# A change to a kernel

A Trainium2 kernel in raw Bass. Each change is traced through the code before it is run; then its result is given, and at the end why.

## The inputs

From the reference program:

~~~python
kernel_name = 'mk_conv_preact_d4_conv_nchw16_29c659'
~~~

The reference program's inputs, by name, type and shape:

~~~text
x: float32 [1, 16, 2048, 2048]
L0_conv_weights: float32 [15, 16, 16]
L0_conv_bias: float32 [15]
L1_conv_weights: float32 [15, 16, 16]
L1_conv_bias: float32 [15]
L2_conv_weights: float32 [15, 16, 16]
L2_conv_bias: float32 [15]
L3_conv_weights: float32 [15, 16, 16]
L3_conv_bias: float32 [15]
~~~

## The kernel

This version passes the check below. Parts that the changes do not touch are left out, as marked.

~~~python
import itertools
from contextlib import ExitStack
import numpy as np
import concourse.bass as bass
from concourse import mybir
LAYERS = 4
CH = 16
BLK = 128
PAIR = 2 * CH
SUB = 4
RANGE = 64
WROWS = 2
WIDE = PAIR * WROWS
COLS = BLK // WIDE
CHUNKS = RANGE // WROWS
REGIONS = CHUNKS // COLS
BANK_REGIONS = 4
MARKS = 2
DATA = PAIR * SUB
EIGHT = 2 * DATA + MARKS * COLS
VW = RANGE // SUB // 2 * EIGHT
QUAD = 4
HALF_AT = 16
BY_STRIP = 2
V_SLOTS = 2 * QUAD
ROWS = 6 * CH
FEATS = 5 * CH
EPS = 1e-5
U_, V_, E_, B_, P_, Q_ = (slice(CH * k, CH * k + CH) for k in range(6))
(D_DIA, D_GAM, D_TRACE, D_RHO, D_TOTAL, R_DIA, SWAP, R_GAM, SAME, S_DIA, S_GAM, ALL_TRACE, R_RHO, S_RHO,
 ALL_TOTAL) = range(15)
def quads(n):
    nb = n // BLK
# ... lines 34 to 43 left out
        count = [len(plain[r]) for r in ranges]
        def left(xyz):
            x, y, z = xyz
            return (count[0] - x - y, count[1] - 3 + x, count[2] - z, count[3] - 6 + z + y)
# ... lines 48 to 52 left out
        for special, (r, use), (s, other) in ((tri[0], (2 * J, x), (2 * J + 1, 3 - x)),
                                              (rect, (2 * J, y), (2 * K + 1, 3 - y)),
                                              (tri[1], (2 * K, z), (2 * K + 1, 3 - z))):
# ... lines 56 to 65 left out
def pair_tiles(n):
    return [tile for group in quads(n)[0] for tile in group]
def quad_ranges(n):
    return [list(dict.fromkeys(piece[2] for tile in group for piece in tile)) for group in quads(n)[0]]
# ... lines 70 to 81 left out
    row = np.arange(RANGE)[:, None]
# ... lines 83 to 85 left out
        for lo, hi, r, J, half in tile:
# ... lines 87 to 99 left out
        for at, g, j, width in strip:
# ... lines 101 to 104 left out
def as_units(z):
    count, _, n = z.shape
    twos = z[:count - 1].reshape(count // 2, 2, BLK, n).transpose(0, 2, 1, 3)
    return np.ascontiguousarray(twos).reshape(count // 2, BLK, 2 * n), np.ascontiguousarray(z[count - 1, :, 0:n // 2])
def put_back(twos_out, half_out, diag_out, n):
    count = len(strips(n))
    o = np.zeros((count, BLK, n), np.float32)
    o[:count - 1] = twos_out.reshape(count // 2, BLK, 2, n).transpose(0, 2, 1, 3).reshape(count - 1, BLK, n)
    o[count - 1, :, 0:n // 2] = half_out
    o = o.reshape(count, SUB, 2, CH, n)
    upper = np.zeros((CH, n, n), np.float32)
    lower = np.zeros((CH, n, n), np.float32)
    for q, strip in enumerate(strips(n)):
        for at, g, j, width in strip:
            upper[:, SUB * g:SUB * g + SUB, j:j + width] = o[q, :, 0, :, at:at + width].transpose(1, 0, 2)
            lower[:, SUB * g:SUB * g + SUB, j:j + width] = o[q, :, 1, :, at:at + width].transpose(1, 0, 2)
    i = np.arange(n)
    res = np.where((i[:, None] > i[None])[None], lower.transpose(0, 2, 1), upper)
    res[:, i, i] = diag_out.transpose(1, 0, 2).reshape(CH, n)
    return res[None]
def constants(n):
    eye = np.eye
    part = np.arange(BLK)
    sub_of, half, chan_of = part // PAIR, part // CH % 2, part % CH
# ... lines 129 to 147 left out
    one = np.ones(BLK)
    pieces = {
        "ident": eye(BLK),
        "sub": (sub_of[:, None] == np.arange(SUB)).astype(np.float64),
        "v_sub": (v_sub[:, None] == np.arange(SUB)).astype(np.float64),
        "v_own": (part[:, None] % WROWS == np.arange(WROWS)).astype(np.float64),
        "pair": ((v_half * CH + v_chan)[:, None] == np.arange(PAIR)) / n,
# ... lines 155 to 172 left out
    where, at = {}, 0
# ... lines 174 to 176 left out
        where[name] = (v.shape[0], at, v.shape[1])
        at += v.shape[1]
    return blob, where
def build(nc, n, v, twos, half, dia, dia_pair, weights, biases, const_f32, twos_out, half_out, out_dia, where):
    F32 = mybir.dt.float32
    ALU, ACT, AX = mybir.AluOpType, mybir.ActivationFunctionType, mybir.AxisListType
    nb = n // BLK
    sums = n // 2 // PAIR
# ... lines 185 to 187 left out
    spans = quad_ranges(n)
    _, late_block, late_quads = quads(n)
# ... lines 190 to 194 left out
    BANK = min(512, n)
# ... lines 196 to 198 left out
    with ctx:
        def sb(name, shape, dt=F32):
            return ctx.enter_context(nc.sbuf_tensor(name, shape, dt))
        def sem(name):
            return ctx.enter_context(nc.semaphore(name))
        Z_OWN = 15
# ... lines 205 to 209 left out
        after = min(V_SLOTS * VW // n, 8) // 2
        TWOS = own_twos + after
# ... lines 212 to 219 left out
        def stores_of(d):
            return 3 if d == 0 else 2 if d < BY_STRIP else 1
        def stored(d, turn):
            return 16 * (turn if d >= BY_STRIP else turn - 1 + stores_of(d))
        def strip_buf(u, k):
            return home(u)[0] if units[u] == (half_strip,) else home(u)[0][:, k * n:(k + 1) * n]
        const = sb("const", [BLK, const_f32.shape[1]])
# ... lines 227 to 238 left out
        gram_own = sb("gram_own", [BLK, PAIR])
        dia_in = sb("dia_in", [BLK, nb, CH])
        dia_cov = sb("dia_cov", [FEATS, FEATS])
        bias_sb = sb("bias_sb", [1, LAYERS, 15])
        beta = sb("beta", [1, LAYERS])
        step_m = sb("step_m", [97, LAYERS, ROWS])
        step_mean = sb("step_mean", [97, LAYERS, ROWS])
        state = sb("state", [ROWS, FEATS + 1])
# ... lines 247 to 255 left out
        col = sb("col", [ROWS, 8])
# ... lines 257 to 260 left out
        k_all = rs[0:1, :, :].rearrange("p r f -> p (r f)")[:, 0:BLK]
        k_col = sb("k_col", [BLK, 1])
        ones = col_sum[0:1, :, :].rearrange("p b c -> p (b c)")
        wsize = LAYERS * 6 * ROWS
        place_size = 2 * wsize + 4 * LAYERS * CH
        early_size = place_size + LAYERS * 15 * CH + 2 * nb * FEATS + LAYERS * ROWS
        early_slots = -(-(early_size + sums * PAIR) // n)
        early_use = ring_own[:, Z_OWN - early_slots:, :].rearrange("p s w -> p (s w)")
        part_sum = ring_own[:, Z_OWN - 1, n // 2:n // 2 + sums * PAIR].rearrange("p (s c) -> p s c", c=PAIR)
        place_buf = early_use[0:CH, 0:place_size]
        at = place_size + LAYERS * 15 * CH
        wt = early_use[0:CH, place_size:at].rearrange("p (l k o) -> p l k o", l=LAYERS, k=15)
        dia2 = early_use[:, at:at + nb * FEATS].rearrange("p (b f) -> p b f", f=FEATS)
        dia2s = early_use[:, at + nb * FEATS:at + 2 * nb * FEATS].rearrange("p (b f) -> p b f", f=FEATS)
        brow = early_use[0:1, at + 2 * nb * FEATS:early_size].rearrange("p (l r) -> p l r", l=LAYERS)
        place = [place_buf[:, m * wsize:(m + 1) * wsize].rearrange("p (l r o) -> p l r o", l=LAYERS, r=6)
                 for m in range(2)]
        wtmp = place_buf[:, 2 * wsize:place_size].rearrange("p (k l o) -> p k l o", k=4, l=LAYERS)
        ps = ctx.enter_context(nc.psum_tensor("ps", [BLK, 8, 512], F32))
        def regions(q):
            half = ps[:, q % 2 * 4:q % 2 * 4 + 4, 0:BANK_REGIONS * (WIDE + MARKS)]
            return half.rearrange("p b (m w) -> p b m w", m=BANK_REGIONS)
        late = slice(late_block * per_block, (late_block + 1) * per_block)
        dia_acc = ps[0:FEATS, 0, 512 - FEATS:512]
        def c(name):
            rows, at, width = where[name]
            return const[0:rows, at:at + width]
# ... lines 288 to 294 left out
        def pairs_of(s):
            got = vbuf[:, s]
            return bass.AP(got.tensor, got.offset, [list(got.ap[0]), [SUB, PAIR], [EIGHT, RANGE // SUB // 2],
                                                    [DATA + MARKS * COLS, 2], [1, SUB]])
# ... lines 299 to 301 left out
        const_in, dia_loaded, weights_in = sem("const_in"), sem("dia_loaded"), sem("weights_in")
        dia_scaled, dia_multiplied, dia_cov_done = sem("dia_scaled"), sem("dia_multiplied"), sem("dia_cov_done")
        gram_done, summed, sum_added = sem("gram_done"), sem("summed"), sem("sum_added")
        gram_staged, gram_added, rows_added = sem("gram_staged"), sem("gram_added"), sem("rows_added")
        spread_early, spread_late = sem("spread_early"), sem("spread_late")
        rs_done, ones_done = sem("rs_done"), sem("ones_done")
        place_done, matrices_in, beta_done = sem("place_done"), sem("matrices_in"), sem("beta_done")
        pool_own, dve_own = sem("pool_own"), sem("dve_own")
        to_pe, from_pe = sem("to_pe"), sem("from_pe")
        f2_ready, f2_done, root_in, root_out = sem("f2_ready"), sem("f2_done"), sem("root_in"), sem("root_out")
# ... lines 312 to 317 left out
        def _(sp):
            def load(d):
                sp.dma_start(two_buf[d % TWOS], twos[d]).then_inc(z_in[d % TWOS], 16)
            for layer in range(LAYERS):
                sp.dma_start(wt[:, layer], weights[layer].rearrange("k c o -> c k o")).then_inc(weights_in, 16)
                sp.dma_start(bias_sb[:, layer], biases[layer].rearrange("(z k) -> z k", z=1)).then_inc(weights_in, 16)
            for t in range(0, len(tiles), 2):
                s = t % V_SLOTS
                if t >= V_SLOTS:
                    sp.wait_ge(gram_done, t - V_SLOTS + 2)
                    sp.wait_ge(summed, t - V_SLOTS + 2)
                sp.dma_start(early[:, s * VW:(s + 2) * VW], v[t // 2]).then_inc(v_in[s // 2], 16)
                if t == V_SLOTS - 2:
                    sp.dma_start(const[:, :], const_f32).then_inc(const_in, 16)
                    sp.dma_start(dia2[:, :, :], dia_pair).then_inc(dia_loaded, 16)
                    sp.dma_start(dia_in[:, :, :], dia).then_inc(dia_loaded, 16)
            sp.wait_ge(matrices_in, 16 * 13)
            sp.wait_ge(dia_cov_done, 1)
            for d in range(own_twos - 1):
                load(d)
            sp.dma_start(half_buf, half).then_inc(z_in[TWOS], 16)
            sp.wait_ge(gram_done, len(tiles))
            sp.wait_ge(summed, len(tiles))
            for d in range(own_twos, TWOS):
                load(d)
            sp.wait_ge(from_pe, 1)
            load(own_twos - 1)
            for d in range(TWOS, half_strip // 2):
                sp.wait_ge(z_out[d % TWOS], stored(d % TWOS, d // TWOS))
                load(d)
            for s in range(TWOS):
                sp.wait_ge(z_out[s], stored(s, len(range(s, half_strip // 2, TWOS))))
            sp.wait_ge(z_out[TWOS], 16)
            sp.wait_ge(dia_out, 16 * 4)
        @block.gpsimd
        def _(pool):
            own = [0]
            def link(ins):
                own[0] += 1
                ins.then_inc(pool_own, 1)
                pool.wait_ge(pool_own, own[0])
            def add_quad(q):
                got = stage[:, q % 2].rearrange("p (m e) w -> p m e w", e=2)
                total = gram_all[:, :, 0:WIDE].rearrange("p (m e) w -> p m e w", e=2)
                pool.wait_ge(gram_staged, q + 1)
                if q:
                    pool.wait_ge(rows_added, q)
                for k, r in enumerate(spans[q]):
                    rows = row_sum[:, r * REGIONS:(r + 1) * REGIONS].rearrange("p (m e) -> p m e", e=2)
                    for e in range(2):
                        last = nc.gpsimd.tensor_tensor(rows[:, :, e], rows[:, :, e],
                                                       got[:, :, e, k if e else WIDE + k], ALU.add)
                last.then_inc(rows_added, 1)
                if q == len(spans) - 1:
                    pool.wait_ge(rows_added, len(spans))
                    pool.wait_ge(matrices_in, 16 * 13)
                    nc.gpsimd.tensor_tensor(spread[:, late], row_sum[:, late].unsqueeze(2).to_broadcast([BLK, per_block, SUB]),
                                            c("v_sub").unsqueeze(1).to_broadcast([BLK, per_block, SUB]),
                                            ALU.mult).then_inc(spread_late, 1)
                if q:
                    pool.wait_ge(gram_added, q)
                for e in range(2):
                    at = MARKS if e else 0
                    last = nc.gpsimd.tensor_tensor(total[:, :, e], total[:, :, e], got[:, :, e, at:at + WIDE], ALU.add)
                last.then_inc(gram_added, 1)
            link(nc.gpsimd.memset(gram_all[:, :, :], 0.0))
            link(nc.gpsimd.memset(col_sum[:, :, :], 0.0))
            link(nc.gpsimd.memset(row_sum[:, :], 0.0))
            pool.wait_ge(weights_in, 16 * 2 * LAYERS)
            coefs, mean_coefs = place
            def w(k):
                return wt[:, :, k, :]
            def put(dst, a, b, op=ALU.add):
                link(nc.gpsimd.tensor_tensor(dst, a, b, op))
            def neg(dst, a):
                link(nc.gpsimd.tensor_scalar(dst, a, -1.0, None, ALU.mult))
            link(nc.gpsimd.memset(coefs, 0.0))
            link(nc.gpsimd.memset(mean_coefs, 0.0))
            UR, VR, ER, BR, PR, QR = range(6)
            for rb, (r, s_, d, on_u, on_v) in ((UR, (R_RHO, S_RHO, D_RHO, SAME, SWAP)),
                                               (VR, (R_GAM, S_GAM, D_GAM, SWAP, SAME))):
                put(coefs[:, :, rb, U_], w(r), w(on_u))
                put(coefs[:, :, rb, V_], w(s_), w(on_v))
                put(coefs[:, :, rb, B_], w(r), w(s_))
                put(coefs[:, :, rb, E_], coefs[:, :, rb, B_], w(d))
            tr, ts, td, tk = (wtmp[:, k] for k in range(4))
            for tmp, a, b in ((tr, R_RHO, R_GAM), (ts, S_RHO, S_GAM), (td, D_RHO, D_GAM)):
                put(tmp, w(a), w(b))
            link(nc.gpsimd.tensor_scalar(wtmp[:, 0:3], wtmp[:, 0:3], 1.0 / n, None, ALU.mult))
            link(nc.gpsimd.tensor_scalar(tk, w(ALL_TOTAL), 1.0 / n, None, ALU.mult))
            eb = coefs[:, :, ER]
            bb = coefs[:, :, BR]
            put(eb[:, :, U_], w(R_DIA), tr)
            put(eb[:, :, V_], w(S_DIA), ts)
            put(eb[:, :, B_], eb[:, :, U_], eb[:, :, V_])
            put(eb[:, :, E_], eb[:, :, B_], w(D_DIA))
            put(eb[:, :, E_], eb[:, :, E_], td)
            put(coefs[:, :, PR, P_], w(SAME), w(SWAP))
            put(coefs[:, :, QR, Q_], w(SAME), w(SWAP), ALU.subtract)
            both = coefs[:, :, PR, P_]
            put(eb[:, :, E_], eb[:, :, E_], both)
            neg(bb[:, :, U_], tr)
            neg(bb[:, :, V_], ts)
            put(bb[:, :, E_], bb[:, :, U_], bb[:, :, V_])
            put(bb[:, :, B_], bb[:, :, E_], both)
            put(bb[:, :, E_], bb[:, :, E_], td, ALU.subtract)
            link(nc.gpsimd.tensor_copy(mean_coefs, coefs))
            mb = mean_coefs
            def more(rb, cols, a, op=ALU.add):
                put(mb[:, :, rb, cols], mb[:, :, rb, cols], a, op)
            for rb, r, s_ in ((UR, R_RHO, S_RHO), (VR, R_GAM, S_GAM), (ER, R_DIA, S_DIA)):
                more(rb, U_, w(s_))
                more(rb, V_, w(r))
            for cols in (U_, V_, E_, B_):
                more(UR, cols, w(ALL_TOTAL))
                more(ER, cols, w(ALL_TRACE))
                more(ER, cols, tk)
                more(BR, cols, tk, ALU.subtract)
            more(UR, E_, w(D_TOTAL))
            more(ER, E_, w(D_TRACE))
            more(ER, U_, ts)
            more(ER, V_, tr)
            more(BR, U_, ts, ALU.subtract)
            more(BR, V_, tr, ALU.subtract)
            link(nc.gpsimd.tensor_scalar(td, w(D_TOTAL), 1.0 / n, None, ALU.mult))
            more(ER, E_, td)
            own[0] += 1
            nc.gpsimd.tensor_tensor(mb[:, :, BR, E_], mb[:, :, BR, E_], td, ALU.subtract).then_inc(pool_own, 1)
            pool.wait_ge(pool_own, own[0])
            nc.gpsimd.memset(col[:, 7:8], 0.0).then_inc(place_done, 1)
            for t, tile in enumerate(tiles):
                pool.wait_ge(summed, t + 1)
                if t:
                    pool.wait_ge(sum_added, t)
                blocks = list(dict.fromkeys(piece[3] for piece in tile))
                for J in blocks:
                    lo = min(piece[0] for piece in tile if piece[3] == J)
                    hi = max(piece[1] for piece in tile if piece[3] == J)
                    last = nc.gpsimd.tensor_tensor(col_sum[lo:hi, J], col_sum[lo:hi, J], part_sum[lo:hi, t % sums], ALU.add)
                last.then_inc(sum_added, 1)
                if t % QUAD == 1 and t > QUAD:
                    add_quad(t // QUAD - 1)
            add_quad(len(spans) - 1)
            pool.wait_ge(gram_added, len(spans))
            left = REGIONS // 2
            while left:
# ... lines 464 to 469 left out
            nc.gpsimd.tensor_tensor(rs[:, 0, 3 * CH:4 * CH], gram_own[:, 0:CH], gram_own[:, CH:], ALU.add)
            nc.gpsimd.tensor_tensor(rs[:, 1, 4 * CH:], gram_own[:, 0:CH], gram_own[:, CH:], ALU.subtract).then_inc(rs_done, 1)
            pool.wait_ge(to_pe, 1)
            nc.gpsimd.memset(ones, 1.0).then_inc(ones_done, 1)
        @block.scalar
        def _(act):
            for q in range(len(spans)):
                act.wait_ge(gram_done, QUAD * (q + 1))
                if q >= 2:
                    act.wait_ge(gram_added, q - 1)
                nc.scalar.activation(stage[:, q % 2].rearrange("p (b m) w -> p b m w", m=BANK_REGIONS),
                                     regions(q), ACT.Copy).then_inc(gram_staged, 1)
                if q == 1:
                    act.wait_ge(dia_multiplied, 1)
                    nc.scalar.activation(dia_cov[:, :], dia_acc, ACT.Copy).then_inc(dia_cov_done, 1)
                if q == 5:
                    act.wait_ge(place_done, 1)
                if 5 <= q < 17:
                    m, rb = divmod(q - 5, 6)
                    dst = (step_m, step_mean)[m]
                    act.dma_start(dst[rb * CH:(rb + 1) * CH], place[m][:, :, rb, :]).then_inc(matrices_in, 16)
                if q == 17:
                    act.wait_ge(beta_done, 1)
                    act.dma_start(step_mean[96:97], brow[:, :, :]).then_inc(matrices_in, 16)
                if q == max(len(spans) - 2, 17):
                    act.wait_ge(matrices_in, 16 * 13)
                    act.wait_ge(rows_added, len(spans) - late_quads)
                    for a in range(SUB):
                        for first, end in [p for p in ((0, late.start), (late.stop, groups)) if p[0] < p[1]]:
# ... lines 499 to 501 left out
            def root(layer):
                act.wait_ge(root_in, layer + 1)
                nc.scalar.activation(col[:, 4:5], col[:, 3:4], ACT.Sqrt).then_inc(root_out, 1)
# ... lines 505 to 534 left out
        def _(dve):
            own = [0]
            def link(ins):
                own[0] += 1
                ins.then_inc(dve_own, 1)
                dve.wait_ge(dve_own, own[0])
            tt = nc.vector.tensor_tensor
            for t in range(len(tiles)):
                s = t % V_SLOTS
                dve.wait_ge(v_in[s // 2], 16 * (t // V_SLOTS + 1))
                if t >= sums:
                    dve.wait_ge(sum_added, t - sums + 1)
                nc.vector.tensor_reduce(
                    part_sum[:, t % sums],
                    pairs_of(s), AX.XYZ, ALU.add).then_inc(summed, 1)
                if t == 4:
                    dve.wait_ge(const_in, 16)
                    dve.wait_ge(dia_loaded, 32)
                    tt(dia2s[:, :, :], dia2[:, :, :], c("dia_scale").unsqueeze(1).to_broadcast([BLK, nb, FEATS]),
                       ALU.mult).then_inc(dia_scaled, 1)
                    nc.vector.tensor_copy(f1[:, :, 2 * CH:3 * CH], dia_in[:, :, :])
                    nc.vector.tensor_reduce(feat_sum[:, 2 * CH:], dia_in[:, :, :].rearrange("p b c -> p c b"), AX.X, ALU.add)
                    nc.vector.tensor_copy(state[:, 0:FEATS], c("state"))
                    link(nc.vector.tensor_copy(state_t[:, :], c("state_t")))
                if t == 8:
                    dve.wait_ge(weights_in, 16 * 2 * LAYERS)
                    link(nc.vector.tensor_reduce(beta[:, :], bias_sb[:, :, :], AX.X, ALU.add))
                    link(nc.vector.memset(brow[:, :, :], 0.0))
                    nc.vector.tensor_copy(brow[:, :, 0:4 * CH],
                                          beta[:, :].unsqueeze(2).to_broadcast([1, LAYERS, 4 * CH])).then_inc(beta_done, 1)
                    link(nc.vector.memset(rs[:, :, :], 0.0))
                    link(nc.vector.memset(normed[:, :], 0.0))
                    nc.vector.memset(normed[96:97, FEATS:FEATS + 1], 1.0)
                    nc.vector.memset(m80[:, :, :], 0.0)
                    link(nc.vector.memset(mean_row[:, :], 0.0))
                if t == 12:
                    dve.wait_ge(dia_cov_done, 1)
                    link(tt(dia_cov[:, :], dia_cov[:, :], c("blocks"), ALU.mult))
            dve.wait_ge(matrices_in, 16 * 13)
            dve.wait_ge(sum_added, len(tiles))
            dve.wait_ge(from_pe, 1)
            by_row = ps[:, 0, 0:nb * PAIR].rearrange("p (b c) -> p b c", c=PAIR)
            nc.vector.scalar_tensor_tensor(f1[:, :, 0:CH], col_sum[:, :, CH:], 1.0 / n, by_row[:, :, 0:CH],
# ... lines 578 to 678 left out
        def _(pe):
            mm = nc.tensor.matmul
            def quad(parity, turn):
                for slot in range(QUAD * parity, QUAD * parity + QUAD):
                    opens, closes = slot % QUAD == 0, slot % QUAD == QUAD - 1
                    if slot % 2 == 0:
                        pe.wait_ge(v_in[slot // 2], 16 * (turn + 1))
                    for k in range(CHUNKS):
                        m, lane = k // COLS, k % COLS * WIDE
                        last = mm(regions(parity)[lane:lane + WIDE, m // BANK_REGIONS, m % BANK_REGIONS],
                                  chunk(slot, k, False), chunk(slot, k, True),
                                  start=opens and m % BANK_REGIONS == 0,
                                  stop=closes and m % BANK_REGIONS == BANK_REGIONS - 1)
                    last.then_inc(gram_done, 1)
            quad(0, 0)
            quad(1, 0)
            pe.wait_ge(gram_staged, 1)
            pe.wait_ge(dia_scaled, 1)
            for b in range(nb):
                last = mm(dia_acc, dia2s[:, b], dia2[:, b], start=b == 0, stop=b == nb - 1)
            last.then_inc(dia_multiplied, 1)
            pe.wait_ge(dia_cov_done, 1)
            with pe.Fori(1, len(spans) // 2) as turn:
                pe.wait_ge(gram_staged, 2 * turn - 1)
                quad(0, turn)
                pe.wait_ge(gram_staged, 2 * turn)
                quad(1, turn)
            moving = const[:, 0:256].bitcast(mybir.dt.bfloat16)
            def spin(count, bank):
                for _ in range(count):
                    mm(ps[:, bank, 0:512], moving[:, 0:BLK], moving, start=True, stop=True)
            def by_rows(b):
                for h in range(2):
                    first = b * per_block + h * per_block // 2
                    last = mm(ps[64 * h:64 * h + 64, 0, b * PAIR:(b + 1) * PAIR],
                              spread[:, first:first + per_block // 2].rearrange("p g a -> p (g a)"),
                              c("pair"), start=True, stop=True)
                return last
            one = ident[0:1, 0:1]
            pe.wait_ge(gram_staged, len(spans) - 1)
            pe.wait_ge(spread_early, 1)
            for b in range(nb):
                if b != late_block:
                    by_rows(b)
            spin(3, 1)
            pe.wait_ge(spread_late, 1)
            by_rows(late_block).then_inc(from_pe, 1)
            spin(6, 1)
            pe.wait_ge(to_pe, 1)
            mm(ps[:, 2, 0:3 * CH], c("mean"), feat_sum[:, :], start=True, stop=True).then_inc(from_pe, 1)
            spin(9, 1)
            pe.wait_ge(to_pe, 2)
            cov = ps[0:FEATS, 3, 0:FEATS]
            for b in range(nb):
                mm(cov, f1[:, b], f1[:, b], start=b == 0, stop=False)
            pe.wait_ge(to_pe, 3)
            mm(ps[0:ROWS, 0, 0:1], mean_row[:, :], one, start=True, stop=True)
            mm(ps[0:FEATS, 0, 1:2], m80[:, 0], one, start=True, stop=True)
            mm(cov, m80[:, 1], m80[:, 0], start=False, stop=False)
            pe.wait_ge(rs_done, 1)
            mm(cov, c("gram_p"), rs[:, 0], start=False, stop=False)
            mm(cov, c("gram_q"), rs[:, 1], start=False, stop=True).then_inc(from_pe, 1)
            spin(3, 1)
            pe_in = 4
            for layer in range(LAYERS):
                if layer > 1:
                    spin(3, 7)
                pe.wait_ge(to_pe, pe_in)
                mm(ps[0:ROWS, 0, 0:1], c("centre"), state[:, FEATS:], start=True, stop=True)
                mm(ps[0:ROWS, 1, 0:FEATS], state_t[:, :], phi[:, :], start=True, stop=True).then_inc(from_pe, 1)
                if layer == 1:
                    pe.wait_ge(f2_done, 1)
                if layer:
                    spin(3, 7)
                pe.wait_ge(to_pe, pe_in + 1)
                mm(ps[0:ROWS, 2, 0:1], c("energy"), col[:, 2:3], start=True, stop=False)
                mm(ps[0:ROWS, 2, 0:1], c("energy_mean"), col[:, 1:2], start=False, stop=True).then_inc(from_pe, 1)
                if layer:
                    spin(9, 7)
                else:
                    pe.wait_ge(gram_staged, len(spans))
                    for b in range(nb):
                        last = nc.tensor.transpose(ps[0:FEATS, 4 + b * BLK // BANK, b * BLK % BANK:b * BLK % BANK + BLK],
                                                   f1[:, b], ident)
# ... lines 763 to 767 left out
                mm(ps[0:FEATS, 0, 256:256 + ROWS], normed[0:ROWS, 0:FEATS], step_m[0:ROWS, layer],
                   start=True, stop=True).then_inc(from_pe, 1)
                pe_in += 3
            spin(3, 7)
            pe.wait_ge(to_pe, pe_in)
            mm(ps[0:1, 2, 0:CH], m_col[:, :], state_t[:, P_], start=True, stop=True)
            mm(ps[:, 0, 0:CH], c("spread_p"), state_t[:, P_], start=True, stop=False)
# ... lines 775 to 815 left out
def kernel(x, **inputs):
# ... lines 817 to 820 left out
    def dram(name, a):
        arrays[name] = a
        aps[name] = nc.dram_tensor(name, a.shape, mybir.dt.from_np(a.dtype), kind="ExternalInput").ap()
        return aps[name]
    x = np.asarray(x)
    n = x.shape[2]
    nb = n // BLK
    blob, where = constants(n)
    pairs, twos_in, half_in = lay_out(x)
    on_diagonal = x[0][:, np.arange(n), np.arange(n)].reshape(CH, nb, BLK).transpose(2, 1, 0)
    twice = np.zeros((BLK, nb, FEATS), np.float32)
    twice[:, :, 3 * CH:4 * CH] = on_diagonal
    twice[:, :, 4 * CH:] = on_diagonal
    v = dram("pairs", pairs)
    twos = dram("strip_in", twos_in)
    half = dram("half_in", half_in)
    dia = dram("dia", np.ascontiguousarray(on_diagonal))
    dia_pair = dram("dia_pair", twice)
    ws = [dram(f"weights{k}", np.ascontiguousarray(inputs[f"L{k}_conv_weights"])) for k in range(LAYERS)]
    bs = [dram(f"bias{k}", np.ascontiguousarray(inputs[f"L{k}_conv_bias"])) for k in range(LAYERS)]
    cf = dram("const_f32", blob)
    twos_out = nc.dram_tensor("out", twos_in.shape, mybir.dt.float32, kind="ExternalOutput").ap()
    half_out = nc.dram_tensor("half_out", half_in.shape, mybir.dt.float32, kind="ExternalOutput").ap()
    out_dia = nc.dram_tensor("out_dia", (4, CH, n // 4), mybir.dt.float32, kind="ExternalOutput").ap()
    build(nc, n, v, twos, half, dia, dia_pair, ws, bs, cf, twos_out, half_out, out_dia, where)
    r = run_bass_kernel_spmd(nc, [arrays], core_ids=[0])
    return put_back(*(np.asarray(r.results[0][k]) for k in ("out", "half_out", "out_dia")), n)
~~~

## The check

Each version is built for the chip and then run in the instruction-level simulator with its race detector on. The run must end, and the outputs must be finite and agree with the reference within bounds. A version can fail by a data race, a semaphore race, a deadlock, NaN or inf, wrong values, a read of memory that it has not written, or a refusal by the build. The simulator fills memory that was never written with NaN and refuses most reads of bytes that still belong to an earlier tile. The race detector takes semaphore waits and drains, with what follows from them, as order. Queue order serves between TensorE's matmuls and transposes, except in the row-tile case below; on another engine it does not order a compute instruction's write after an earlier compute instruction's read, whatever the distance. It also counts as data races, when nothing orders them, two engines on one PSUM bank and 32-partition quadrant, reads included; two matmuls from different row tiles of one tiling mode into one bank and quadrant; and two Pool instructions in which different Q7 cores both read or both write the same 16 partitions, the cores being counted from each operand's start partition. A wait on an engine's compute instruction covers its earlier compute instructions. Most reads of SBUF or PSUM bytes last written under another tensor's name are refused, padding included.

## Change 1, to the kernel above

~~~diff
--- before.py
+++ after.py
@@ -20,6 +20,8 @@
 EIGHT = 2 * DATA + MARKS * COLS
 VW = RANGE // SUB // 2 * EIGHT
 QUAD = 4
+DIA_TURN = 3
+PLACE_FROM = 8
 HALF_AT = 16
 BY_STRIP = 2
 V_SLOTS = 2 * QUAD
@@ -122,6 +124,50 @@
     res = np.where((i[:, None] > i[None])[None], lower.transpose(0, 2, 1), upper)
     res[:, i, i] = diag_out.transpose(1, 0, 2).reshape(CH, n)
     return res[None]
+def matrix_terms(n):
+    U, V, E, B, P, Q = range(6)
+    step = np.zeros((6, 6, 15))
+    for row, rho, s, d, on_u, on_v in ((U, R_RHO, S_RHO, D_RHO, SAME, SWAP), (V, R_GAM, S_GAM, D_GAM, SWAP, SAME)):
+        step[row, U, [rho, on_u]] += 1
+        step[row, V, [s, on_v]] += 1
+        step[row, B, [rho, s]] += 1
+        step[row, E, [rho, s, d]] += 1
+    step[E, U, [R_RHO, R_GAM]] += 1 / n
+    step[E, V, [S_RHO, S_GAM]] += 1 / n
+    step[E, U, R_DIA] += 1
+    step[E, V, S_DIA] += 1
+    step[E, B] += step[E, U] + step[E, V]
+    step[E, E] += step[E, B]
+    step[E, E, [D_RHO, D_GAM]] += 1 / n
+    step[E, E, [D_DIA, SAME, SWAP]] += 1
+    step[B, U, [R_RHO, R_GAM]] -= 1 / n
+    step[B, V, [S_RHO, S_GAM]] -= 1 / n
+    step[B, B] += step[B, U] + step[B, V]
+    step[B, E] += step[B, B]
+    step[B, E, [D_RHO, D_GAM]] -= 1 / n
+    step[B, B, [SAME, SWAP]] += 1
+    step[P, P, [SAME, SWAP]] += 1
+    step[Q, Q, SAME] += 1
+    step[Q, Q, SWAP] -= 1
+    more = np.zeros((6, 6, 15))
+    for row, rho, s in ((U, R_RHO, S_RHO), (V, R_GAM, S_GAM), (E, R_DIA, S_DIA)):
+        more[row, U, s] += 1
+        more[row, V, rho] += 1
+    for o in (U, V, E, B):
+        more[U, o, ALL_TOTAL] += 1
+        more[E, o, ALL_TRACE] += 1
+        more[E, o, ALL_TOTAL] += 1 / n
+        more[B, o, ALL_TOTAL] -= 1 / n
+    more[U, E, D_TOTAL] += 1
+    more[E, E, D_TRACE] += 1
+    more[E, E, D_TOTAL] += 1 / n
+    more[B, E, D_TOTAL] -= 1 / n
+    for row, by in ((E, 1 / n), (B, -1 / n)):
+        more[row, U, [S_RHO, S_GAM]] += by
+        more[row, V, [R_RHO, R_GAM]] += by
+    def listed(a):
+        return [(o, k, a[:, o, k]) for o in range(6) for k in range(15) if a[:, o, k].any()]
+    return listed(step), listed(more)
 def constants(n):
     eye = np.eye
     part = np.arange(BLK)
@@ -148,6 +194,7 @@
     one = np.ones(BLK)
     pieces = {
         "ident": eye(BLK),
+        "terms": np.repeat(np.array([by for part in matrix_terms(n) for _, _, by in part]).T, CH, axis=0),
         "sub": (sub_of[:, None] == np.arange(SUB)).astype(np.float64),
         "v_sub": (v_sub[:, None] == np.arange(SUB)).astype(np.float64),
         "v_own": (part[:, None] % WROWS == np.arange(WROWS)).astype(np.float64),
@@ -177,7 +224,7 @@
         where[name] = (v.shape[0], at, v.shape[1])
         at += v.shape[1]
     return blob, where
-def build(nc, n, v, twos, half, dia, dia_pair, weights, biases, const_f32, twos_out, half_out, out_dia, where):
+def build(nc, n, v, twos, half, dia, weights, biases, const_f32, twos_out, half_out, out_dia, where):
     F32 = mybir.dt.float32
     ALU, ACT, AX = mybir.AluOpType, mybir.ActivationFunctionType, mybir.AxisListType
     nb = n // BLK
@@ -239,8 +286,8 @@
         gram_own = sb("gram_own", [BLK, PAIR])
         dia_in = sb("dia_in", [BLK, nb, CH])
         dia_cov = sb("dia_cov", [FEATS, FEATS])
-        bias_sb = sb("bias_sb", [1, LAYERS, 15])
-        beta = sb("beta", [1, LAYERS])
+        bias_sb = sb("bias_sb", [97, LAYERS, 15])
+        beta = sb("beta", [97, LAYERS])
         step_m = sb("step_m", [97, LAYERS, ROWS])
         step_mean = sb("step_mean", [97, LAYERS, ROWS])
         state = sb("state", [ROWS, FEATS + 1])
@@ -261,21 +308,15 @@
         k_all = rs[0:1, :, :].rearrange("p r f -> p (r f)")[:, 0:BLK]
         k_col = sb("k_col", [BLK, 1])
         ones = col_sum[0:1, :, :].rearrange("p b c -> p (b c)")
-        wsize = LAYERS * 6 * ROWS
-        place_size = 2 * wsize + 4 * LAYERS * CH
-        early_size = place_size + LAYERS * 15 * CH + 2 * nb * FEATS + LAYERS * ROWS
-        early_slots = -(-(early_size + sums * PAIR) // n)
+        early_size = LAYERS * 16 * CH + 2 * nb * FEATS
+        early_slots = -(-(early_size + n // 2 + sums * PAIR) // n)
         early_use = ring_own[:, Z_OWN - early_slots:, :].rearrange("p s w -> p (s w)")
         part_sum = ring_own[:, Z_OWN - 1, n // 2:n // 2 + sums * PAIR].rearrange("p (s c) -> p s c", c=PAIR)
-        place_buf = early_use[0:CH, 0:place_size]
-        at = place_size + LAYERS * 15 * CH
-        wt = early_use[0:CH, place_size:at].rearrange("p (l k o) -> p l k o", l=LAYERS, k=15)
+        at = LAYERS * 15 * CH
+        wt = early_use[0:ROWS, 0:at].rearrange("p (k l o) -> p k l o", l=LAYERS, k=15)
         dia2 = early_use[:, at:at + nb * FEATS].rearrange("p (b f) -> p b f", f=FEATS)
         dia2s = early_use[:, at + nb * FEATS:at + 2 * nb * FEATS].rearrange("p (b f) -> p b f", f=FEATS)
-        brow = early_use[0:1, at + 2 * nb * FEATS:early_size].rearrange("p (l r) -> p l r", l=LAYERS)
-        place = [place_buf[:, m * wsize:(m + 1) * wsize].rearrange("p (l r o) -> p l r o", l=LAYERS, r=6)
-                 for m in range(2)]
-        wtmp = place_buf[:, 2 * wsize:place_size].rearrange("p (k l o) -> p k l o", k=4, l=LAYERS)
+        part_w = early_use[0:ROWS, at + 2 * nb * FEATS:at + 2 * nb * FEATS + LAYERS * CH].rearrange("p (l o) -> p l o", l=LAYERS)
         ps = ctx.enter_context(nc.psum_tensor("ps", [BLK, 8, 512], F32))
         def regions(q):
             half = ps[:, q % 2 * 4:q % 2 * 4 + 4, 0:BANK_REGIONS * (WIDE + MARKS)]
@@ -305,7 +346,9 @@
         gram_staged, gram_added, rows_added = sem("gram_staged"), sem("gram_added"), sem("rows_added")
         spread_early, spread_late = sem("spread_early"), sem("spread_late")
         rs_done, ones_done = sem("rs_done"), sem("ones_done")
-        place_done, matrices_in, beta_done = sem("place_done"), sem("matrices_in"), sem("beta_done")
+        matrices_in, biases_in = sem("matrices_in"), sem("biases_in")
+        mean_cleared = sem("mean_cleared")
+        dia_cleared, dia_built = sem("dia_cleared"), sem("dia_built")
         pool_own, dve_own = sem("pool_own"), sem("dve_own")
         to_pe, from_pe = sem("to_pe"), sem("from_pe")
         f2_ready, f2_done, root_in, root_out = sem("f2_ready"), sem("f2_done"), sem("root_in"), sem("root_out")
@@ -318,9 +361,6 @@
         def _(sp):
             def load(d):
                 sp.dma_start(two_buf[d % TWOS], twos[d]).then_inc(z_in[d % TWOS], 16)
-            for layer in range(LAYERS):
-                sp.dma_start(wt[:, layer], weights[layer].rearrange("k c o -> c k o")).then_inc(weights_in, 16)
-                sp.dma_start(bias_sb[:, layer], biases[layer].rearrange("(z k) -> z k", z=1)).then_inc(weights_in, 16)
             for t in range(0, len(tiles), 2):
                 s = t % V_SLOTS
                 if t >= V_SLOTS:
@@ -329,9 +369,8 @@
                 sp.dma_start(early[:, s * VW:(s + 2) * VW], v[t // 2]).then_inc(v_in[s // 2], 16)
                 if t == V_SLOTS - 2:
                     sp.dma_start(const[:, :], const_f32).then_inc(const_in, 16)
-                    sp.dma_start(dia2[:, :, :], dia_pair).then_inc(dia_loaded, 16)
                     sp.dma_start(dia_in[:, :, :], dia).then_inc(dia_loaded, 16)
-            sp.wait_ge(matrices_in, 16 * 13)
+            sp.wait_ge(matrices_in, 1)
             sp.wait_ge(dia_cov_done, 1)
             for d in range(own_twos - 1):
                 load(d)
@@ -370,7 +409,7 @@
                 last.then_inc(rows_added, 1)
                 if q == len(spans) - 1:
                     pool.wait_ge(rows_added, len(spans))
-                    pool.wait_ge(matrices_in, 16 * 13)
+                    pool.wait_ge(matrices_in, 1)
                     nc.gpsimd.tensor_tensor(spread[:, late], row_sum[:, late].unsqueeze(2).to_broadcast([BLK, per_block, SUB]),
                                             c("v_sub").unsqueeze(1).to_broadcast([BLK, per_block, SUB]),
                                             ALU.mult).then_inc(spread_late, 1)
@@ -383,68 +422,33 @@
             link(nc.gpsimd.memset(gram_all[:, :, :], 0.0))
             link(nc.gpsimd.memset(col_sum[:, :, :], 0.0))
             link(nc.gpsimd.memset(row_sum[:, :], 0.0))
-            pool.wait_ge(weights_in, 16 * 2 * LAYERS)
-            coefs, mean_coefs = place
-            def w(k):
-                return wt[:, :, k, :]
-            def put(dst, a, b, op=ALU.add):
-                link(nc.gpsimd.tensor_tensor(dst, a, b, op))
-            def neg(dst, a):
-                link(nc.gpsimd.tensor_scalar(dst, a, -1.0, None, ALU.mult))
-            link(nc.gpsimd.memset(coefs, 0.0))
-            link(nc.gpsimd.memset(mean_coefs, 0.0))
-            UR, VR, ER, BR, PR, QR = range(6)
-            for rb, (r, s_, d, on_u, on_v) in ((UR, (R_RHO, S_RHO, D_RHO, SAME, SWAP)),
-                                               (VR, (R_GAM, S_GAM, D_GAM, SWAP, SAME))):
-                put(coefs[:, :, rb, U_], w(r), w(on_u))
-                put(coefs[:, :, rb, V_], w(s_), w(on_v))
-                put(coefs[:, :, rb, B_], w(r), w(s_))
-                put(coefs[:, :, rb, E_], coefs[:, :, rb, B_], w(d))
-            tr, ts, td, tk = (wtmp[:, k] for k in range(4))
-            for tmp, a, b in ((tr, R_RHO, R_GAM), (ts, S_RHO, S_GAM), (td, D_RHO, D_GAM)):
-                put(tmp, w(a), w(b))
-            link(nc.gpsimd.tensor_scalar(wtmp[:, 0:3], wtmp[:, 0:3], 1.0 / n, None, ALU.mult))
-            link(nc.gpsimd.tensor_scalar(tk, w(ALL_TOTAL), 1.0 / n, None, ALU.mult))
-            eb = coefs[:, :, ER]
-            bb = coefs[:, :, BR]
-            put(eb[:, :, U_], w(R_DIA), tr)
-            put(eb[:, :, V_], w(S_DIA), ts)
-            put(eb[:, :, B_], eb[:, :, U_], eb[:, :, V_])
-            put(eb[:, :, E_], eb[:, :, B_], w(D_DIA))
-            put(eb[:, :, E_], eb[:, :, E_], td)
-            put(coefs[:, :, PR, P_], w(SAME), w(SWAP))
-            put(coefs[:, :, QR, Q_], w(SAME), w(SWAP), ALU.subtract)
-            both = coefs[:, :, PR, P_]
-            put(eb[:, :, E_], eb[:, :, E_], both)
-            neg(bb[:, :, U_], tr)
-            neg(bb[:, :, V_], ts)
-            put(bb[:, :, E_], bb[:, :, U_], bb[:, :, V_])
-            put(bb[:, :, B_], bb[:, :, E_], both)
-            put(bb[:, :, E_], bb[:, :, E_], td, ALU.subtract)
-            link(nc.gpsimd.tensor_copy(mean_coefs, coefs))
-            mb = mean_coefs
-            def more(rb, cols, a, op=ALU.add):
-                put(mb[:, :, rb, cols], mb[:, :, rb, cols], a, op)
-            for rb, r, s_ in ((UR, R_RHO, S_RHO), (VR, R_GAM, S_GAM), (ER, R_DIA, S_DIA)):
-                more(rb, U_, w(s_))
-                more(rb, V_, w(r))
-            for cols in (U_, V_, E_, B_):
-                more(UR, cols, w(ALL_TOTAL))
-                more(ER, cols, w(ALL_TRACE))
-                more(ER, cols, tk)
-                more(BR, cols, tk, ALU.subtract)
-            more(UR, E_, w(D_TOTAL))
-            more(ER, E_, w(D_TRACE))
-            more(ER, U_, ts)
-            more(ER, V_, tr)
-            more(BR, U_, ts, ALU.subtract)
-            more(BR, V_, tr, ALU.subtract)
-            link(nc.gpsimd.tensor_scalar(td, w(D_TOTAL), 1.0 / n, None, ALU.mult))
-            more(ER, E_, td)
-            own[0] += 1
-            nc.gpsimd.tensor_tensor(mb[:, :, BR, E_], mb[:, :, BR, E_], td, ALU.subtract).then_inc(pool_own, 1)
-            pool.wait_ge(pool_own, own[0])
-            nc.gpsimd.memset(col[:, 7:8], 0.0).then_inc(place_done, 1)
+            nc.gpsimd.memset(dia2[:, :, :], 0.0).then_inc(dia_cleared, 1)
+            pool.wait_ge(dia_cleared, 1)
+            def matrices():
+                step_terms, more_terms = matrix_terms(n)
+                by = c("terms")
+                pool.wait_ge(weights_in, 16)
+                pool.wait_ge(const_in, 16)
+                pool.wait_ge(mean_cleared, 1)
+                link(nc.gpsimd.memset(step_m[0:ROWS], 0.0))
+                yield
+                for i, (o, k, _) in enumerate(step_terms):
+                    dst = step_m[0:ROWS, :, o * CH:(o + 1) * CH]
+                    link(nc.gpsimd.tensor_scalar(part_w, wt[:, k], by[:, i:i + 1], None, ALU.mult))
+                    link(nc.gpsimd.tensor_tensor(dst, dst, part_w, ALU.add))
+                    if i % 2:
+                        yield
+                link(nc.gpsimd.tensor_copy(step_mean[0:ROWS], step_m[0:ROWS]))
+                yield
+                for i, (o, k, _) in enumerate(more_terms):
+                    j = len(step_terms) + i
+                    dst = step_mean[0:ROWS, :, o * CH:(o + 1) * CH]
+                    link(nc.gpsimd.tensor_scalar(part_w, wt[:, k], by[:, j:j + 1], None, ALU.mult))
+                    link(nc.gpsimd.tensor_tensor(dst, dst, part_w, ALU.add))
+                    if i % 2:
+                        yield
+                nc.gpsimd.drain().then_inc(matrices_in, 1)
+            between = matrices()
             for t, tile in enumerate(tiles):
                 pool.wait_ge(summed, t + 1)
                 if t:
@@ -455,6 +459,9 @@
                     hi = max(piece[1] for piece in tile if piece[3] == J)
                     last = nc.gpsimd.tensor_tensor(col_sum[lo:hi, J], col_sum[lo:hi, J], part_sum[lo:hi, t % sums], ALU.add)
                 last.then_inc(sum_added, 1)
+                if t >= PLACE_FROM:
+                    pool.wait_ge(sum_added, t + 1)
+                    next(between, None)
                 if t % QUAD == 1 and t > QUAD:
                     add_quad(t // QUAD - 1)
             add_quad(len(spans) - 1)
@@ -473,6 +480,8 @@
             nc.gpsimd.memset(ones, 1.0).then_inc(ones_done, 1)
         @block.scalar
         def _(act):
+            act.dma_start(wt[:, :, :, :].rearrange("p k l o -> p (k l o)"), weights).then_inc(weights_in, 16)
+            act.dma_start(bias_sb[96:97, :, :].rearrange("p l k -> p (l k)"), biases).then_inc(biases_in, 16)
             for q in range(len(spans)):
                 act.wait_ge(gram_done, QUAD * (q + 1))
                 if q >= 2:
@@ -480,19 +489,16 @@
                 nc.scalar.activation(stage[:, q % 2].rearrange("p (b m) w -> p b m w", m=BANK_REGIONS),
                                      regions(q), ACT.Copy).then_inc(gram_staged, 1)
                 if q == 1:
+                    act.wait_ge(dia_loaded, 16)
+                    act.wait_ge(dia_cleared, 1)
+                    for first in (3 * CH, 4 * CH):
+                        nc.scalar.activation(dia2[:, :, first:first + CH], dia_in[:, :, :], ACT.Copy).then_inc(dia_built, 1)
+                if q == DIA_TURN * 2 - 1:
                     act.wait_ge(dia_multiplied, 1)
                     nc.scalar.activation(dia_cov[:, :], dia_acc, ACT.Copy).then_inc(dia_cov_done, 1)
-                if q == 5:
-                    act.wait_ge(place_done, 1)
-                if 5 <= q < 17:
-                    m, rb = divmod(q - 5, 6)
-                    dst = (step_m, step_mean)[m]
-                    act.dma_start(dst[rb * CH:(rb + 1) * CH], place[m][:, :, rb, :]).then_inc(matrices_in, 16)
-                if q == 17:
-                    act.wait_ge(beta_done, 1)
-                    act.dma_start(step_mean[96:97], brow[:, :, :]).then_inc(matrices_in, 16)
-                if q == max(len(spans) - 2, 17):
-                    act.wait_ge(matrices_in, 16 * 13)
+                if q == len(spans) - 2:
+                    act.wait_ge(const_in, 16)
+                    act.wait_ge(matrices_in, 1)
                     act.wait_ge(rows_added, len(spans) - late_quads)
                     for a in range(SUB):
                         for first, end in [p for p in ((0, late.start), (late.stop, groups)) if p[0] < p[1]]:
@@ -547,30 +553,33 @@
                 nc.vector.tensor_reduce(
                     part_sum[:, t % sums],
                     pairs_of(s), AX.XYZ, ALU.add).then_inc(summed, 1)
-                if t == 4:
+                if t == 12:
                     dve.wait_ge(const_in, 16)
-                    dve.wait_ge(dia_loaded, 32)
+                    dve.wait_ge(dia_loaded, 16)
+                    dve.wait_ge(dia_built, 2)
                     tt(dia2s[:, :, :], dia2[:, :, :], c("dia_scale").unsqueeze(1).to_broadcast([BLK, nb, FEATS]),
                        ALU.mult).then_inc(dia_scaled, 1)
                     nc.vector.tensor_copy(f1[:, :, 2 * CH:3 * CH], dia_in[:, :, :])
                     nc.vector.tensor_reduce(feat_sum[:, 2 * CH:], dia_in[:, :, :].rearrange("p b c -> p c b"), AX.X, ALU.add)
                     nc.vector.tensor_copy(state[:, 0:FEATS], c("state"))
                     link(nc.vector.tensor_copy(state_t[:, :], c("state_t")))
-                if t == 8:
-                    dve.wait_ge(weights_in, 16 * 2 * LAYERS)
-                    link(nc.vector.tensor_reduce(beta[:, :], bias_sb[:, :, :], AX.X, ALU.add))
-                    link(nc.vector.memset(brow[:, :, :], 0.0))
-                    nc.vector.tensor_copy(brow[:, :, 0:4 * CH],
-                                          beta[:, :].unsqueeze(2).to_broadcast([1, LAYERS, 4 * CH])).then_inc(beta_done, 1)
+                if t == 1:
+                    nc.vector.memset(step_mean[96:97], 0.0).then_inc(mean_cleared, 1)
+                if t == 16:
+                    dve.wait_ge(biases_in, 16)
+                    dve.wait_ge(mean_cleared, 1)
+                    link(nc.vector.tensor_reduce(beta[96:97], bias_sb[96:97], AX.X, ALU.add))
+                    nc.vector.tensor_copy(step_mean[96:97, :, 0:4 * CH],
+                                          beta[96:97].unsqueeze(2).to_broadcast([1, LAYERS, 4 * CH]))
                     link(nc.vector.memset(rs[:, :, :], 0.0))
                     link(nc.vector.memset(normed[:, :], 0.0))
                     nc.vector.memset(normed[96:97, FEATS:FEATS + 1], 1.0)
                     nc.vector.memset(m80[:, :, :], 0.0)
                     link(nc.vector.memset(mean_row[:, :], 0.0))
-                if t == 12:
+                if t == 8 * DIA_TURN:
                     dve.wait_ge(dia_cov_done, 1)
                     link(tt(dia_cov[:, :], dia_cov[:, :], c("blocks"), ALU.mult))
-            dve.wait_ge(matrices_in, 16 * 13)
+            dve.wait_ge(matrices_in, 1)
             dve.wait_ge(sum_added, len(tiles))
             dve.wait_ge(from_pe, 1)
             by_row = ps[:, 0, 0:nb * PAIR].rearrange("p (b c) -> p b c", c=PAIR)
@@ -692,21 +701,24 @@
                     last.then_inc(gram_done, 1)
             quad(0, 0)
             quad(1, 0)
-            pe.wait_ge(gram_staged, 1)
+            def turns(first, end):
+                with pe.Fori(first, end) as turn:
+                    pe.wait_ge(gram_staged, 2 * turn - 1)
+                    quad(0, turn)
+                    pe.wait_ge(gram_staged, 2 * turn)
+                    quad(1, turn)
+            turns(1, DIA_TURN)
+            pe.wait_ge(gram_staged, 2 * DIA_TURN - 1)
             pe.wait_ge(dia_scaled, 1)
             for b in range(nb):
                 last = mm(dia_acc, dia2s[:, b], dia2[:, b], start=b == 0, stop=b == nb - 1)
             last.then_inc(dia_multiplied, 1)
             pe.wait_ge(dia_cov_done, 1)
-            with pe.Fori(1, len(spans) // 2) as turn:
-                pe.wait_ge(gram_staged, 2 * turn - 1)
-                quad(0, turn)
-                pe.wait_ge(gram_staged, 2 * turn)
-                quad(1, turn)
-            moving = const[:, 0:256].bitcast(mybir.dt.bfloat16)
-            def spin(count, bank):
+            turns(DIA_TURN, len(spans) // 2)
+            moving = const[:, 0:192].bitcast(mybir.dt.bfloat16)
+            def spin(count, bank=1):
                 for _ in range(count):
-                    mm(ps[:, bank, 0:512], moving[:, 0:BLK], moving, start=True, stop=True)
+                    mm(ps[:, bank, BLK:512], moving[:, 0:BLK], moving, start=True, stop=True)
             def by_rows(b):
                 for h in range(2):
                     first = b * per_block + h * per_block // 2
@@ -720,13 +732,13 @@
             for b in range(nb):
                 if b != late_block:
                     by_rows(b)
-            spin(3, 1)
+            spin(4)
             pe.wait_ge(spread_late, 1)
             by_rows(late_block).then_inc(from_pe, 1)
-            spin(6, 1)
+            spin(11)
             pe.wait_ge(to_pe, 1)
             mm(ps[:, 2, 0:3 * CH], c("mean"), feat_sum[:, :], start=True, stop=True).then_inc(from_pe, 1)
-            spin(9, 1)
+            spin(14)
             pe.wait_ge(to_pe, 2)
             cov = ps[0:FEATS, 3, 0:FEATS]
             for b in range(nb):
@@ -738,25 +750,25 @@
             pe.wait_ge(rs_done, 1)
             mm(cov, c("gram_p"), rs[:, 0], start=False, stop=False)
             mm(cov, c("gram_q"), rs[:, 1], start=False, stop=True).then_inc(from_pe, 1)
-            spin(3, 1)
+            spin(6)
             pe_in = 4
             for layer in range(LAYERS):
-                if layer > 1:
-                    spin(3, 7)
+                if layer:
+                    spin(4)
                 pe.wait_ge(to_pe, pe_in)
                 mm(ps[0:ROWS, 0, 0:1], c("centre"), state[:, FEATS:], start=True, stop=True)
                 mm(ps[0:ROWS, 1, 0:FEATS], state_t[:, :], phi[:, :], start=True, stop=True).then_inc(from_pe, 1)
                 if layer == 1:
                     pe.wait_ge(f2_done, 1)
-                if layer:
-                    spin(3, 7)
+                if layer == 0:
+                    pe.wait_ge(gram_staged, len(spans))
+                spin(5, 7)
                 pe.wait_ge(to_pe, pe_in + 1)
                 mm(ps[0:ROWS, 2, 0:1], c("energy"), col[:, 2:3], start=True, stop=False)
                 mm(ps[0:ROWS, 2, 0:1], c("energy_mean"), col[:, 1:2], start=False, stop=True).then_inc(from_pe, 1)
                 if layer:
-                    spin(9, 7)
+                    spin(13)
                 else:
-                    pe.wait_ge(gram_staged, len(spans))
                     for b in range(nb):
                         last = nc.tensor.transpose(ps[0:FEATS, 4 + b * BLK // BANK, b * BLK % BANK:b * BLK % BANK + BLK],
                                                    f1[:, b], ident)
@@ -768,7 +780,7 @@
                 mm(ps[0:FEATS, 0, 256:256 + ROWS], normed[0:ROWS, 0:FEATS], step_m[0:ROWS, layer],
                    start=True, stop=True).then_inc(from_pe, 1)
                 pe_in += 3
-            spin(3, 7)
+            spin(4)
             pe.wait_ge(to_pe, pe_in)
             mm(ps[0:1, 2, 0:CH], m_col[:, :], state_t[:, P_], start=True, stop=True)
             mm(ps[:, 0, 0:CH], c("spread_p"), state_t[:, P_], start=True, stop=False)
@@ -828,20 +840,18 @@
     blob, where = constants(n)
     pairs, twos_in, half_in = lay_out(x)
     on_diagonal = x[0][:, np.arange(n), np.arange(n)].reshape(CH, nb, BLK).transpose(2, 1, 0)
-    twice = np.zeros((BLK, nb, FEATS), np.float32)
-    twice[:, :, 3 * CH:4 * CH] = on_diagonal
-    twice[:, :, 4 * CH:] = on_diagonal
     v = dram("pairs", pairs)
     twos = dram("strip_in", twos_in)
     half = dram("half_in", half_in)
     dia = dram("dia", np.ascontiguousarray(on_diagonal))
-    dia_pair = dram("dia_pair", twice)
-    ws = [dram(f"weights{k}", np.ascontiguousarray(inputs[f"L{k}_conv_weights"])) for k in range(LAYERS)]
-    bs = [dram(f"bias{k}", np.ascontiguousarray(inputs[f"L{k}_conv_bias"])) for k in range(LAYERS)]
+    by_layer = np.stack([np.asarray(inputs[f"L{k}_conv_weights"]) for k in range(LAYERS)])
+    by_channel = by_layer.transpose(2, 1, 0, 3).reshape(CH, 15 * LAYERS * CH)
+    ws = dram("weights", np.ascontiguousarray(np.tile(by_channel, (6, 1))))
+    bs = dram("biases", np.concatenate([np.asarray(inputs[f"L{k}_conv_bias"]) for k in range(LAYERS)])[None])
     cf = dram("const_f32", blob)
     twos_out = nc.dram_tensor("out", twos_in.shape, mybir.dt.float32, kind="ExternalOutput").ap()
     half_out = nc.dram_tensor("half_out", half_in.shape, mybir.dt.float32, kind="ExternalOutput").ap()
     out_dia = nc.dram_tensor("out_dia", (4, CH, n // 4), mybir.dt.float32, kind="ExternalOutput").ap()
-    build(nc, n, v, twos, half, dia, dia_pair, ws, bs, cf, twos_out, half_out, out_dia, where)
+    build(nc, n, v, twos, half, dia, ws, bs, cf, twos_out, half_out, out_dia, where)
     r = run_bass_kernel_spmd(nc, [arrays], core_ids=[0])
     return put_back(*(np.asarray(r.results[0][k]) for k in ("out", "half_out", "out_dia")), n)
~~~

### Trace

1. Hunks in order.
- `DIA_TURN = 3`, `PLACE_FROM = 8`.
- `matrix_terms` and the `"terms"` piece in `const` (96 rows, one column per term).
- `dia_pair` goes; `bias_sb` and `beta` grow to 97 partitions.
- `early_use` re-laid: `wt` (96 partitions, k outermost), `dia2`, `dia2s`, `part_w`.
- New semaphores `biases_in`, `mean_cleared`, `dia_cleared`, `dia_built`; `matrices_in` counts to 1.
- SP: weight loads go; `dia_loaded` reaches 16.
- Pool: memset of `dia2`; generator `matrices()` writes `step_m`, `step_mean`, stepped from t = 8.
- ACT: two DMAs; `dia2` built at q = 1; `dia_cov` copy at q = 5.
- DVE: blocks move to t = 12, 1, 16, 24; writes `step_mean[96:97]`.
- PE: `dia_acc` group moves after turn 2; `spin` writes columns 128..511, default bank 1, new counts.
- Host: weights tiled six times.

Partly left out: `quads`, `constants`, DVE lines 578 to 678, PE lines 763 to 767, ACT lines 499 to 534.

2. Size. The old `q == 17` implies at least 18 spans; the transposes into bank `4 + b * BLK // BANK` with bank 7 kept for spins fit nb up to 12. An n of 1024 with 34 spans and 136 tiles is taken as the working case, as an assumption: 1024·1024/2 pairs over 64·64 per tile gives 128 plus the diagonal.

3. Does the generator finish? `step` terms per output column, union over rows: U: R_RHO, SAME, R_GAM, SWAP, R_DIA = 5; V: 5; E: R_RHO, S_RHO, D_RHO, R_GAM, S_GAM, D_GAM, R_DIA, S_DIA, D_DIA, SAME, SWAP = 11; B: 4 + R_DIA, S_DIA, SAME, SWAP = 8; P 2; Q 2. Total 33, 16 yields. `more`: U: S_RHO, S_GAM, S_DIA, ALL_TOTAL, ALL_TRACE = 5; V 5; E 4; B 2 = 16, 8 yields. Yields 1 + 16 + 1 + 8 = 26, so call 27 emits the drain at t = 34, inside 72 or more tiles. `matrices_in` reaches 1.

4. Values. Old `bb[E] = bb[U] + bb[V] - td`, `bb[B] = bb[U] + bb[V] + both`. New: `step[B, E] += step[B, B]` comes before `step[B, B, [SAME, SWAP]] += 1`, which matches. Row E: `eb[E] = eb[B] + D_DIA + td + both` matches. `more` matches line by line, including `ts` on U and `tr` on V. Host: (l,k,c,o) transposed by (2,1,0,3) gives (c,k,l,o), tiled to partition 16·row + c; `np.repeat(..., CH, axis=0)` gives the same partition order. The terms agree.

5. Layout for n = 1024: `early_size` = 1024 + 1280 = 2304; `sums * PAIR` = 512; slots = ceil(3328/1024) = 4. `part_w` ends at 960 + 1280 + 64 = 2304; `part_sum` starts at 3·1024 + 512 = 3584. No overlap. SP reloads the ring after `matrices_in` (drain covers `wt`, `part_w` reads) and `dia_cov_done` (follows the PE reads of `dia2`, `dia2s`). `const` grows by 49 columns, small.

6. Pool chain. Every generator instruction is `link`ed, so `part_w` write, read and rewrite are ordered. All operands start at partition 0 over 96 partitions, so the cores line up. The `col_sum[lo:hi]` add before is closed by `pool.wait_ge(sum_added, t + 1)`. After `add_quad` at t = 9, the next `next()` follows that wait at t = 10, which covers earlier Pool instructions. The pointer scalar `by[:, i:i + 1]` is fp32 SBUF on 96 partitions, behind `const_in`.

7. Deadlock around the dia block. Pool memset and wait on `dia_cleared`; ACT at q = 1 waits `dia_loaded` (SP issues at t = 6), increments `dia_built` twice; DVE t = 12 waits 2. DVE t = 12 needs `v_in` turn 1, needing `gram_done` 6, available. PE waits `gram_staged` 5 (q = 4 copied banks 0 to 3), runs `dia_acc`, ACT at q = 5 copies it. ACT q = 5 needs `gram_added` 4: `add_quad(3)` at Pool t = 17, needing `summed` 18, which DVE gives before t = 24. PE quad(1,2) needs tiles 20 to 23, loaded after `summed` 14 and 16. DVE t = 24 waits `v_in` for tile 24 (`gram_done` 18, `summed` 18), then `dia_cov_done`. No cycle. PE waits `dia_cov_done` before turn 3 reopens bank 0.

8. `step_mean[96:97]`: memset at t = 1, copy at t = 16 behind `mean_cleared`; disjoint from Pool's rows 0 to 95. The copy is covered by the later `link`, and DVE signals `to_pe` afterwards. PE's `step_m` read follows DVE's `matrices_in` wait. The dropped `memset(col[:, 7:8])` only carried `place_done` in the printed lines.

9. Spin columns. `moving` is 192 fp32 = 384 bf16, output `BLK:512` is 384 wide; shapes agree, behind `const_in` through `dia_scaled`.

10. Spin in bank 7, layer 0. The wait `gram_staged, len(spans)` now precedes it, so ACT's last stage copy of banks 4 to 7 is done. At n = 1024 transposes use banks 4 and 5.

11. Spins moved from bank 7 to bank 1. In each layer `mm(ps[0:ROWS, 1, 0:FEATS], state_t, phi).then_inc(from_pe, 1)` writes bank 1 for another engine to read. The spin directly after it stays in bank 7. `spin(13)` runs after `pe.wait_ge(to_pe, pe_in + 1)` and the energy matmul. The energy matmul reads `col[:, 2:3]`, which depends on the bank 1 product, so the reader of bank 1 plausibly finished before that `to_pe` increment; the wait covers earlier DVE instructions. Is bank 1 read again after `pe_in + 1`? Those DVE lines are left out. `spin(4)` at the top of layers 1 to 3 follows the matmul into `ps[0:FEATS, 0, 256:...]` and its neighbour in lines 763 to 767, whose bank is unseen. If that neighbour targets bank 1, DVE reads it while `spin(4)` writes bank 1 with no wait: moving the columns does not help, since the Trainium skill page "PSUM — Partial Sum Buffer" states that two engines collide on a bank and quadrant even at disjoint columns. The old code chose bank 7 for these, and skipped layer 1's top spin (`layer > 1`), consistent with the transposed banks and `f2_done`. The printed lines show no bank 1 reader at either spin.

12. Weighing. No printed fault was found in counts, layout, values or waits. The riskiest new access is `spin(13)` and `spin(4)` in bank 1; `pe.wait_ge(to_pe, pe_in + 1)` closes it against the printed bank 1 product, while a later unseen reader would give a PSUM bank race. On the printed lines a pass is expected.

Verdict before the run: it passes the check (chance of passing: 62 in 100).

### Result

The version passed the check. It also gave the right result on a Trainium2 chip.

## Why change 1 passed

A near version failed with a data race:

~~~text
PsumBankConflict: PSUM bank conflict (core 0): Activation READ(ps) and the earlier PE WRITE(ps) both use PSUM bank 0, partitions 0-31, and nothing orders them: the earlier instruction is PE instruction #791 and engine Activation is only synchronized with PE instructions through #784.
Prior Instruction I-5688 :  PE Matmult out=[dt.float32@ps_set+198:[[4096, 64], [1, 66]]] in=[dt.float32@early_set+388:[[16640, 128], [2, 66]], dt.float32@early_set+392:[[16640, 128], [2, 64]]] start_tensor_calc=False stop_tensor_calc=False tile_size=(128, 64) tile_position=(0, 0) 
[cut]
~~~

From that version to this one:

~~~diff
--- before.py
+++ after.py
@@ -714,9 +714,10 @@
                 last = mm(dia_acc, dia2s[:, b], dia2[:, b], start=b == 0, stop=b == nb - 1)
             last.then_inc(dia_multiplied, 1)
+            pe.wait_ge(dia_cov_done, 1)
             turns(DIA_TURN, len(spans) // 2)
             moving = const[:, 0:192].bitcast(mybir.dt.bfloat16)
-            def spin(count):
+            def spin(count, bank=1):
                 for _ in range(count):
-                    mm(ps[:, 1, BLK:512], moving[:, 0:BLK], moving, start=True, stop=True)
+                    mm(ps[:, bank, BLK:512], moving[:, 0:BLK], moving, start=True, stop=True)
             def by_rows(b):
                 for h in range(2):
@@ -760,5 +761,7 @@
                 if layer == 1:
                     pe.wait_ge(f2_done, 1)
-                spin(5)
+                if layer == 0:
+                    pe.wait_ge(gram_staged, len(spans))
+                spin(5, 7)
                 pe.wait_ge(to_pe, pe_in + 1)
                 mm(ps[0:ROWS, 2, 0:1], c("energy"), col[:, 2:3], start=True, stop=False)
@@ -767,5 +770,4 @@
                     spin(13)
                 else:
-                    pe.wait_ge(gram_staged, len(spans))
                     for b in range(nb):
                         last = nc.tensor.transpose(ps[0:FEATS, 4 + b * BLK // BANK, b * BLK % BANK:b * BLK % BANK + BLK],
~~~

`dia_acc = ps[0:FEATS, 0, 512 - FEATS:512]` shares PSUM bank 0 with `regions(0)`, which `quad(0, turn)` writes. Three waits order the bank's users. `pe.wait_ge(gram_staged, 2 * DIA_TURN - 1)` puts the `dia_acc` matmuls after ACT's copy of q = 4 (banks 0 to 3). `act.wait_ge(dia_multiplied, 1)` puts ACT's copy into `dia_cov` after those matmuls. `pe.wait_ge(dia_cov_done, 1)` holds `turns(DIA_TURN, ...)` until that copy completes.

The near version lacks the third wait. There, turn 3 opens with `pe.wait_ge(gram_staged, 2 * turn - 1)`, value 5, already met, so `quad(0, 3)` writes bank 0 while ACT has still to read `dia_acc`. The message shows a PE matmul 64 partitions by 66 columns (`WIDE + MARKS`), instruction #791, while ACT is synchronized only through #784, seven instructions earlier. The offset 198 = 3·66 on partitions 0 to 63 is chunk k = 6, the seventh matmul of a quad, which fits #784 being the matmul that increments `dia_multiplied`. The ACT read is not named. In the printed lines the only other ACT reads of bank 0 are the stage copies, which `gram_done` and `gram_staged` order on both sides, so the `dia_cov` copy remains. The other hunks between the two versions concern the spin in banks 1 and 7 and do not touch bank 0.

The region columns 0 to 263 and `dia_acc` columns 432 to 511 are disjoint, which does not help. The rule comes from the message and from the Trainium skill page "PSUM — Partial Sum Buffer": two engines on one bank and quadrant collide even at different columns. The near version on a chip: not run. The original kernel carried the same wait before its loop.

The trace in hindsight. Step 7 decided it: "PE waits `dia_cov_done` before turn 3 reopens bank 0" is the line the near version lacked, though the last step ranked the bank 1 spins as riskier. Step 2 is false in its tile count: a tile holds 128 partitions by 2048 data values, which at `PAIR` = 32 is 8192 pairs, two 64·64 blocks and not one. An n of 1024 would give about 68 tiles and 17 spans, below the 18 spans that the step itself required. Recounts hold: 33 and 16 terms, 26 yields, drain at t = 34, 49 new columns, 384-wide spin. Steps 5 and 10 rested on that assumed n = 1024; the printed shape of x gives n = 2048. If the message counts matmuls, #784 is 768 quad matmuls plus 16, which points to nb = 16, above the bound of 12 in step 2; the transposes then reach bank 7, and `pe.wait_ge(f2_done, 1)` stands before the later `spin(5, 7)`. Step 11 rested on left-out DVE and PE lines; the pass under the race detector settles that `spin(13)` and `spin(4)` meet no unordered bank 1 reader in the simulator.

To carry over. When a matmul group is moved among loops that reuse its PSUM bank, check for a PE wait on the other engine's read of that result before the next PE write to the same bank and quadrant, even at disjoint columns.
